# A change to a kernel

A Trainium2 kernel in raw Bass. Each change is traced through the code before it is run; then its result is given, and at the end why.

## The inputs

The reference program's inputs, by name, type and shape:

~~~text
x: float32 [32, 128, 2048]
cond_128: float32 [32, 128]
fside_S_0: float32 [128]
L0_cond_weight: float32 [128, 32, 9]
L0_cond_c_weight: float32 [128, 128]
L1_cond_W0: float32 [128, 128]
L1_cond_b0: float32 [128]
L1_cond_W1: float32 [128, 128]
L1_cond_b1: float32 [128]
L1_cond_W2: float32 [128, 8]
L1_cond_b2: float32 [8]
L1_cond_weight: float32 [8, 128, 128, 1]
L1_cond_bias_k: float32 [8, 128]
L2_cond_weight: float32 [128, 32, 9]
L2_cond_c_weight: float32 [128, 128]
L3_cond_W0: float32 [128, 128]
L3_cond_b0: float32 [128]
L3_cond_W1: float32 [128, 128]
L3_cond_b1: float32 [128]
L3_cond_W2: float32 [128, 8]
L3_cond_b2: float32 [8]
L3_cond_weight: float32 [8, 128, 128, 1]
L3_cond_bias_k: float32 [8, 128]
~~~

## The kernel

This version passes the check below. Lines that stand in the diff are not repeated here, as marked.

~~~python
from contextlib import ExitStack
# ... lines 2 to 10 stand in the diff
G = 4
CG = P // G
K = 9
PH = P // CG
N = L // PH
NE = 8
REACH = 3
# ... lines 18 to 23 stand in the diff
        def sb(name, shape, dt=F32):
            return ctx.enter_context(nc.sbuf_tensor(name, shape, dt))
        def sem(name):
            return ctx.enter_context(nc.semaphore(name))
        cond_t = sb("cond_t", [P, NB])
# ... lines 29 to 34 stand in the diff
        w2 = [sb(f"w2_{l}", [P, NE]) for l in range(2)]
        b0 = [sb(f"b0_{l}", [P, 1]) for l in range(2)]
# ... lines 37 to 42 stand in the diff
        top = [sb(f"top{l}", [NB, 1]) for l in range(2)]
        expo = [sb(f"expo{l}", [NB, NE]) for l in range(2)]
        total = [sb(f"total{l}", [NB, 1]) for l in range(2)]
        att = [sb(f"att{l}", [NB, NE]) for l in range(2)]
        att_diag = [sb(f"att_diag{l}", [NB, NB, NE]) for l in range(2)]
# ... lines 48 to 101 stand in the diff
            def load_x(b, s):
                sp.dma_start(x_in[s][:], t["x"][bass.ds(b, 1), :, :].rearrange("b c l -> (b c) l")
                             ).then_inc(x_loaded[s], 16)
            def move_x(i, s):
# ... lines 106 to 122 stand in the diff
                    for s in range(NS):
                        move_x(i + 1, s)
                for s in range(NS):
                    b = sample(i, s)
# ... lines 127 to 138 stand in the diff
            for s in range(NS):
# ... lines 140 to 155 stand in the diff
                half, n = NE // 2, 1
                while half:
                    pool.wait_ge(pool_step, done + n)
# ... lines 159 to 342 stand in the diff
    by_group = w.reshape(G, CG, CG, K)
    for p in range(PH):
        for q in range(PH):
            for m in range(REACH):
                tap = PH * (m - 1) + p - q + K // 2
                if 0 <= tap < K:
                    t[p, :, :, q, m, :] = by_group[:, :, :, tap].transpose(2, 0, 1)
    return t.reshape(P, G, PH, REACH, CG)
def kernel(**inputs):
    import numpy as np
    import concourse.bacc as bacc
    from concourse.bass_utils import run_bass_kernel_spmd
    a = {k: np.asarray(v) for k, v in inputs.items()}
    lay = {"x": a["x"], "cond_t": a["cond_128"].T, "fside": a["fside_S_0"].reshape(P, 1),
           "eye": np.eye(P, dtype=np.float32)}
# ... lines 358 to 369 stand in the diff
         for k, v in lay.items()}
    out = nc.dram_tensor("out", (NB, P, L), F32, kind="ExternalOutput").ap()
    build(nc, t, out)
    r = run_bass_kernel_spmd(nc, [{f"in_{k}": v for k, v in lay.items()}], core_ids=[0])
    return r.results[0]["out"]
~~~

## The check

Each version is built for the chip and then run in the instruction-level simulator with its race detector on. The run must end, and the outputs must be finite and agree with the reference within bounds. A version can fail by a data race, a semaphore race, a deadlock, NaN or inf, wrong values, a read of memory that it has not written, or a refusal by the build. The simulator fills memory that was never written with NaN and refuses most reads of bytes that still belong to an earlier tile.

## Change 1, to the kernel above

~~~diff
--- before.py
+++ after.py
@@ -2,9 +2,12 @@
 import concourse.bass as bass
 from concourse import mybir
 F32 = mybir.dt.float32
+F16 = mybir.dt.float16
+I32 = mybir.dt.int32
 ALU = mybir.AluOpType
 ACT = mybir.ActivationFunctionType
 AX = mybir.AxisListType
+MAX = bass.bass_isa.ReduceOp.max
 P = 128
 NB = 32
 L = 2048
@@ -18,6 +21,18 @@
 NS = 2
 PAIRS = NB // NS
 MOVES = PH * G
+HI, LO = 0, 1
+PASSES = ((HI, HI), (HI, LO), (LO, HI))
+EXPONENT = 0x7F800000
+VALUE_TOP = 2.0 ** 14
+WEIGHT_TOP = 2.0 ** 13
+TINY = 2.0 ** -60
+S_X, S_MIX0, S_CONV1, S_MIX1, S_OUT, S_MORE = 0, 1, 2, 3, 4, 5
+NSC = S_MORE + G - 1
+B_CONV = (0, 2)
+B_MIX0 = (1, 4, 5, 6)
+B_MIX1 = 3
+NBIAS = NSC - 1
 def build(nc, t, out):
     ctx = ExitStack()
     with ctx:
@@ -29,6 +44,7 @@
         eye = sb("eye_sb", [P, P])
         fside = sb("fside_sb", [P, 1])
         toep = [sb(f"toep{l}", [P, G, PH, REACH, CG]) for l in range(2)]
+        conv_rows = [sb(f"conv_rows{l}", [P, CG * K]) for l in range(2)]
         cw_t = [sb(f"cw_t{l}", [P, P]) for l in range(2)]
         w0 = [sb(f"w0_{l}", [P, P]) for l in range(2)]
         w1 = [sb(f"w1_{l}", [P, P]) for l in range(2)]
@@ -37,6 +53,7 @@
         b1 = [sb(f"b1_{l}", [P, 1]) for l in range(2)]
         b2 = [sb(f"b2_{l}", [NB, NE]) for l in range(2)]
         experts = [sb(f"experts{l}", [P, NE, P]) for l in range(2)]
+        expert_rows = sb("expert_rows", [P, NE, P])
         bias_k = [sb(f"bias_k{l}", [NE, P]) for l in range(2)]
         hid = [sb(f"hid{l}", [P, 2, NB]) for l in range(2)]
         logit = [sb(f"logit{l}", [NB, NE]) for l in range(2)]
@@ -48,54 +65,88 @@
         att_t = [sb(f"att_t{l}", [NE, NB]) for l in range(2)]
         ones = sb("ones", [NB, P])
         att_all = [sb(f"att_all{l}", [P, NB, NE]) for l in range(2)]
-        biases = sb("biases", [P, NB, 3 + G])
-        bias_now = [sb(f"bias_now{s}", [P, 3 + G]) for s in range(NS)]
+        eye_scaled = [sb(f"eye_scaled{l}", [P, P]) for l in range(2)]
+        toep_half = [sb(f"toep_half{l}", [P, 2, G, PH, REACH, CG], F16) for l in range(2)]
+        biases = sb("biases", [P, NB, NBIAS])
+        row_top = sb("row_top", [P, NE])
+        toep_max = sb("toep_max", [P, 2])
+        stats = sb("stats", [P, 9])
+        stats_all = sb("stats_all", [P, 9])
+        weight_scale = sb("weight_scale", [P, 4])
+        weight_undo = sb("weight_undo", [P, 4])
+        grow = sb("grow", [P, NSC])
+        shift = sb("shift", [P, NSC])
         x_in = [sb(f"x_in{s}", [P, L]) for s in range(NS)]
-        x_ph = [sb(f"x_ph{s}", [P, PH, N]) for s in range(NS)]
-        conv_in = [[sb(f"conv_in{l}_{s}", [P, G, N + 2]) for s in range(NS)] for l in range(2)]
-        mix_in = [[sb(f"mix_in{l}_{s}", [P, PH, N]) for s in range(NS)] for l in range(2)]
+        x_max = [sb(f"x_max{s}", [P, 1]) for s in range(NS)]
+        x_all = [sb(f"x_all{s}", [P, 1]) for s in range(NS)]
+        bound = [sb(f"bound{s}", [P, NSC]) for s in range(NS)]
+        power = [sb(f"power{s}", [P, NSC]) for s in range(NS)]
+        scale = [sb(f"scale{s}", [P, NSC]) for s in range(NS)]
+        factor = [sb(f"factor{s}", [P, 4]) for s in range(NS)]
+        affine_next = [sb(f"affine_next{s}", [P, 4 + NBIAS]) for s in range(NS)]
+        affine = [sb(f"affine{s}", [P, 4 + NBIAS]) for s in range(NS)]
+        x_ph = [sb(f"x_ph{s}", [P, 2, PH, N], F16) for s in range(NS)]
+        conv_in = [[sb(f"conv_in{l}_{s}", [P, 2, G, N + 2], F16) for s in range(NS)] for l in range(2)]
+        mix_in = [[sb(f"mix_in{l}_{s}", [P, 2, PH, N], F16) for s in range(NS)] for l in range(2)]
+        value = [sb(f"value{s}", [P, 4, N]) for s in range(NS)]
         y_out = [sb(f"y_out{s}", [P, L]) for s in range(NS)]
         prod = [sb(f"prod{l}", [P, NE, P]) for l in range(2)]
-        mat = [[sb(f"mat{l}_{s}", [P, P]) for s in range(NS)] for l in range(2)]
+        mat = [sb(f"mat{l}", [P, P]) for l in range(2)]
+        mat_half = [[sb(f"mat_half{l}_{s}", [P, 2, P], F16) for s in range(NS)] for l in range(2)]
         banks = [ctx.enter_context(nc.psum_tensor(f"bank{i}", [P, N], F32)) for i in range(8)]
-        loads = []
-        loads.append((cond_t, t["cond_t"]))
+        load_toep = [(toep[0], t["toep0"]), (eye, t["eye"])]
+        load_router = [(cond_t, t["cond_t"])]
         for l in range(2):
-            loads += [(w0[l], t[f"w0_{l}"]), (b0[l], t[f"b0_{l}"]), (w1[l], t[f"w1_{l}"]),
-                      (b1[l], t[f"b1_{l}"]), (w2[l], t[f"w2_{l}"]), (b2[l], t[f"b2_{l}"]),
-                      (bias_k[l], t[f"bias_k{l}"]), (cw_t[l], t[f"cw_t{l}"])]
-        loads += [(eye, t["eye"]), (fside, t["fside"])]
-        for l in range(2):
-            loads += [(toep[l], t[f"toep{l}"]), (experts[l], t[f"experts{l}"])]
-        ALL = 16 * len(loads)
-        consts = sem("consts")
+            load_router += [(w0[l], t[f"w0_{l}"]), (b0[l], t[f"b0_{l}"]), (w1[l], t[f"w1_{l}"]),
+                            (b1[l], t[f"b1_{l}"]), (w2[l], t[f"w2_{l}"]), (b2[l], t[f"b2_{l}"]),
+                            (bias_k[l], t[f"bias_k{l}"]), (cw_t[l], t[f"cw_t{l}"])]
+        load_router += [(fside, t["fside"])]
+        load_rest = [(experts[0], t["experts0"]), (toep[1], t["toep1"]), (experts[1], t["experts1"]),
+                     (conv_rows[0], t["conv_rows0"]), (conv_rows[1], t["conv_rows1"]),
+                     (expert_rows, t["expert_rows"])]
+        toep_loaded = sem("toep_loaded")
+        router_loaded = sem("router_loaded")
+        rest_loaded = sem("rest_loaded")
+        TOEP, ROUTER, REST = 16 * len(load_toep), 16 * len(load_router), 16 * len(load_rest)
         x_loaded = [sem(f"x_loaded{s}") for s in range(NS)]
+        x_max_ready = sem("x_max_ready")
+        x_all_ready = sem("x_all_ready")
+        x_scale_ready = sem("x_scale_ready")
+        x_high = sem("x_high")
         x_split = sem("x_split")
         x_moved = [sem(f"x_moved{s}") for s in range(NS)]
-        conv_done = [sem(f"conv_done{l}") for l in range(2)]
-        mix_done = [sem(f"mix_done{l}") for l in range(2)]
-        mix_in_ready = [sem(f"mix_in_ready{l}") for l in range(2)]
-        conv1_in_ready = sem("conv1_in_ready")
+        affine_ready = sem("affine_ready")
+        product = [sem(f"product{k}") for k in range(4)]
+        valued = [sem(f"valued{k}") for k in range(3)]
+        split = [sem(f"split{k}") for k in range(3)]
         y_ready = sem("y_ready")
         y_stored = [sem(f"y_stored{s}") for s in range(NS)]
         mat_ready = [sem(f"mat_ready{l}") for l in range(2)]
         pool_step = sem("pool_step")
         dve_step = sem("dve_step")
-        act_step = sem("act_step")
-        s_z = sem("mlp_product")
-        s_h = sem("hidden_ready")
-        s_att = sem("att_stage")
-        s_pe = sem("setup_product")
-        setup_dve = sem("setup_dve")
-        bias_ready = sem("bias_ready")
+        ones_ready = sem("ones_ready")
+        borders_zero = sem("borders_zero")
+        toep_max_ready = sem("toep_max_ready")
+        toep_max_all = sem("toep_max_all")
+        toep_ready = sem("toep_ready")
+        stats_ready = sem("stats_ready")
+        stats_reduced = sem("stats_reduced")
+        att_all_ready = sem("att_all_ready")
+        router_product = sem("router_product")
+        router_hidden = sem("router_hidden")
+        logit_ready = sem("logit_ready")
+        exp_ready = sem("exp_ready")
+        att_ready = sem("att_ready")
+        att_t_ready = sem("att_t_ready")
+        spread_product = sem("spread_product")
+        conv_bias_product = sem("conv_bias_product")
+        mix_bias_product = sem("mix_bias_product")
         def sample(i, s):
             return i * NS + s
-        def bias(s, col):
-            return bias_now[s][:, col:col + 1]
-        def each_pair(eng, body):
-            with eng.Fori(0, PAIRS - 1) as i:
-                body(i, False)
-            body(PAIRS - 1, True)
+        def repeats(i):
+            return not isinstance(i, int) or i > 0
+        def layer_input(k, s):
+            return conv_in[1][s][:, :, :, 1:N + 1] if k == 1 else mix_in[k // 2][s][:]
         block = ctx.enter_context(nc.Block())
         @block.sync
         def _(sp):
@@ -106,17 +157,17 @@
                 sp.wait_ge(x_split, sample(i, s) + 1)
                 for p in range(PH):
                     for g in range(G):
-                        sp.dma_start(conv_in[0][s][CG * p:CG * (p + 1), g, 1:N + 1],
-                                     x_ph[s][CG * g:CG * (g + 1), p, :]).then_inc(x_moved[s], 16)
+                        sp.dma_start(conv_in[0][s][CG * p:CG * (p + 1), :, g, 1:N + 1],
+                                     x_ph[s][CG * g:CG * (g + 1), :, p, :]).then_inc(x_moved[s], 16)
             for s in range(NS):
                 load_x(s, s)
-            for dst, src in loads:
-                sp.dma_start(dst[:], src).then_inc(consts, 16)
-            sp.wait_ge(setup_dve, 1)
+            for dst, src in load_toep:
+                sp.dma_start(dst[:], src).then_inc(toep_loaded, 16)
+            for dst, src in load_rest:
+                sp.dma_start(dst[:], src).then_inc(rest_loaded, 16)
+            sp.wait_ge(borders_zero, 1)
             for s in range(NS):
                 move_x(0, s)
-            for s in range(NS):
-                sp.wait_ge(x_split, s + 1)
                 load_x(NS + s, s)
             def pair(i, last):
                 if not last:
@@ -127,12 +178,9 @@
                     sp.wait_ge(y_ready, PH * (b + 1))
                     sp.dma_start(out[bass.ds(b, 1), :, :].rearrange("b c l -> (b c) l"), y_out[s][:]
                                  ).then_inc(y_stored[s], 16)
-            def body(i, last):
-                pair(i, last)
             with sp.Fori(0, PAIRS - 2) as i:
                 pair(i, False)
                 for s in range(NS):
-                    sp.wait_ge(x_split, sample(i + 1, s) + 1)
                     load_x(sample(i + 2, s), s)
             pair(PAIRS - 2, False)
             pair(PAIRS - 1, True)
@@ -140,16 +188,16 @@
                 sp.wait_ge(y_stored[s], 16 * PAIRS)
         @block.gpsimd
         def _(pool):
-            nc.gpsimd.memset(ones[:], 1.0).then_inc(pool_step, 1)
-            pool.wait_ge(s_att, 6)
-            pool.wait_ge(consts, ALL)
-            STEPS = 4
-            def mix_matrix(l, i, s, first):
-                b = sample(i, s)
-                done = (b * 2 + l) * STEPS + 1
-                if not first:
-                    pool.wait_ge(mix_done[l], PH * (b - NS + 1))
-                if s or not first:
+            SUMS = 5
+            def all_reduce(i, s):
+                b = sample(i, s)
+                pool.wait_ge(x_max_ready, b + 1)
+                pool.wait_ge(ones_ready, 1)
+                nc.gpsimd.partition_all_reduce(x_all[s][:], x_max[s][:], P, MAX).then_inc(x_all_ready, 1)
+            def mix_matrix(l, i, s):
+                b = sample(i, s)
+                done = (b * 2 + l) * SUMS
+                if s or repeats(i):
                     pool.wait_ge(mat_ready[l], b)
                 weight = att_all[l][:, bass.ds(b, 1), :].rearrange("p b k -> p (b k)").unsqueeze(2).broadcast_to([P, NE, P])
                 nc.gpsimd.tensor_tensor(prod[l][:], experts[l][:], weight, ALU.mult).then_inc(pool_step, 1)
@@ -159,184 +207,342 @@
                     nc.gpsimd.tensor_tensor(prod[l][:, 0:half, :], prod[l][:, 0:half, :],
                                             prod[l][:, half:2 * half, :], ALU.add).then_inc(pool_step, 1)
                     half, n = half // 2, n + 1
+                if repeats(i):
+                    pool.wait_ge(product[2 * l + 1], PH * (b - NS + 1))
                 pool.wait_ge(pool_step, done + n)
-                nc.gpsimd.tensor_tensor(mat[l][s][:], prod[l][:, 0, :], eye[:], ALU.add
+                nc.gpsimd.tensor_tensor(mat_half[l][s][:, HI, :], prod[l][:, 0, :], eye_scaled[l][:], ALU.add)
+                nc.gpsimd.tensor_tensor(mat[l][:], prod[l][:, 0, :], eye_scaled[l][:], ALU.add).then_inc(pool_step, 1)
+                pool.wait_ge(pool_step, done + n + 1)
+                nc.gpsimd.tensor_tensor(mat_half[l][s][:, LO, :], mat[l][:], mat_half[l][s][:, HI, :], ALU.subtract
                                         ).then_inc(mat_ready[l], 1)
-            for s in range(NS):
+            nc.gpsimd.memset(ones[:], 1.0).then_inc(ones_ready, 1)
+            all_reduce(0, 0)
+            pool.wait_ge(toep_max_ready, 1)
+            nc.gpsimd.partition_all_reduce(toep_max[:, 1:2], toep_max[:, 0:1], P, MAX).then_inc(toep_max_all, 1)
+            all_reduce(0, 1)
+            pool.wait_ge(stats_ready, 1)
+            nc.gpsimd.partition_all_reduce(stats_all[:], stats[:], P, MAX).then_inc(stats_reduced, 1)
+            pool.wait_ge(att_all_ready, 1)
+            for l in range(2):
+                for s in range(NS):
+                    mix_matrix(l, 0, s)
+            with pool.Fori(1, PAIRS) as i:
+                for s in range(NS):
+                    all_reduce(i, s)
                 for l in range(2):
-                    mix_matrix(l, 0, s, True)
-            with pool.Fori(1, PAIRS) as i:
-                for s in range(NS):
-                    for l in range(2):
-                        mix_matrix(l, i, s, False)
+                    for s in range(NS):
+                        mix_matrix(l, i, s)
         @block.scalar
         def _(act):
-            def split_x(i, s, earlier):
-                b = sample(i, s)
-                act.wait_ge(x_loaded[s], 16 * (i + 1))
-                if earlier:
+            def high_x(i, s):
+                b = sample(i, s)
+                act.wait_ge(x_scale_ready, b + 1)
+                if repeats(i):
                     act.wait_ge(x_moved[s], 16 * MOVES * i)
-                nc.scalar.activation(x_ph[s][:], x_in[s][:].rearrange("c (n p) -> c p n", p=PH),
-                                     ACT.Copy).then_inc(x_split, 1)
+                nc.scalar.activation(x_ph[s][:, HI, :, :], x_in[s][:].rearrange("c (n p) -> c p n", p=PH),
+                                     ACT.Identity, scale=scale[s][:, S_X:S_X + 1]).then_inc(x_high, 1)
+            def evacuate(k, i, s):
+                b = sample(i, s)
+                for q in range(4):
+                    act.wait_ge(product[k], 4 * b + q + 1)
+                    if k < 3:
+                        dst, done = value[s][:, q, :], valued[k]
+                    else:
+                        dst, done = y_out[s][:].rearrange("c (n p) -> c p n", p=PH)[:, q, :], y_ready
+                    col = 4 + (B_CONV[0], B_MIX0[q], B_CONV[1], B_MIX1)[k]
+                    nc.scalar.activation(dst, banks[4 * s + q][:], ACT.Identity, bias=affine[s][:, col:col + 1],
+                                         scale=affine[s][:, k:k + 1]).then_inc(done, 1)
+            for dst, src in load_router:
+                act.dma_start(dst[:], src).then_inc(router_loaded, 16)
+            act.wait_ge(router_loaded, ROUTER)
+            for l in range(2):
+                act.wait_ge(router_product, l + 1)
+                nc.scalar.activation(hid[l][:, 0, :], banks[4 + l][:, 0:NB], ACT.Gelu, bias=b0[l][:]).then_inc(router_hidden, 1)
+            for l in range(2):
+                act.wait_ge(router_product, l + 3)
+                nc.scalar.activation(hid[l][:, 1, :], banks[4 + l][:, NB:2 * NB], ACT.Gelu, bias=b1[l][:]).then_inc(router_hidden, 1)
             for s in range(NS):
-                split_x(0, s, False)
-            act.wait_ge(consts, ALL)
-            for l in range(2):
-                act.wait_ge(s_z, l + 1)
-                nc.scalar.activation(hid[l][:, 0, :], banks[l][:, 0:NB], ACT.Gelu, bias=b0[l][:]).then_inc(s_h, 1)
-            for l in range(2):
-                act.wait_ge(s_z, l + 3)
-                nc.scalar.activation(hid[l][:, 1, :], banks[l][:, NB:2 * NB], ACT.Gelu, bias=b1[l][:]).then_inc(s_h, 1)
-            for l in range(2):
-                act.wait_ge(s_att, l + 1)
-                nc.scalar.activation(expo[l][:], logit[l][:], ACT.Exp, accum_out=total[l][:]).then_inc(act_step, 1)
+                high_x(0, s)
+            for l in range(2):
+                act.wait_ge(logit_ready, l + 1)
+                nc.scalar.activation(expo[l][:], logit[l][:], ACT.Exp, accum_out=total[l][:]).then_inc(exp_ready, 1)
             def body(i, last):
-                act.wait_ge(bias_ready, sample(i, NS))
-                for l in range(2):
-                    for s in range(NS):
-                        b = sample(i, s)
-                        for q in range(PH):
-                            act.wait_ge(conv_done[l], PH * b + q + 1)
-                            nc.scalar.activation(mix_in[l][s][:, q, :], banks[PH * s + q][:], ACT.Identity,
-                                                 bias=bias(s, 0 if l == 0 else 1 + G)).then_inc(mix_in_ready[l], 1)
-                    if l == 0 and not last:
-                        for s in range(NS):
-                            split_x(i + 1, s, True)
-            act.wait_ge(setup_dve, 2)
-            each_pair(act, body)
+                act.wait_ge(affine_ready, sample(i, NS))
+                for s in range(NS):
+                    evacuate(0, i, s)
+                for s in range(NS):
+                    evacuate(1, i, s)
+                for s in range(NS):
+                    if not last:
+                        high_x(i + 1, s)
+                    evacuate(2, i, s)
+                for s in range(NS):
+                    if repeats(i):
+                        act.wait_ge(y_stored[s], 16 * i)
+                    evacuate(3, i, s)
+            body(0, False)
+            with act.Fori(1, PAIRS - 1) as i:
+                body(i, False)
+            body(PAIRS - 1, True)
         @block.vector
         def _(dve):
-            count = [0]
-            def step(ins):
-                count[0] += 1
+            before, made = [0], [0]
+            PER_TURN = 3 * NS * 4 + NS * 2 + NS * 5
+            def step(ins, i=0):
+                made[0] += 1
                 ins.then_inc(dve_step, 1)
-                dve.wait_ge(dve_step, count[0])
-            for l in range(2):
-                for s in range(NS):
-                    nc.vector.memset(conv_in[l][s][:, :, 0:1], 0.0)
-                    last = nc.vector.memset(conv_in[l][s][:, :, N + 1:N + 2], 0.0)
-            last.then_inc(setup_dve, 1)
-            dve.wait_ge(consts, ALL)
-            for l in range(2):
+                dve.wait_ge(dve_step, before[0] + made[0] + PER_TURN * i)
+            def largest_x(i, s):
+                dve.wait_ge(x_loaded[s], 16 * (i + 1))
+                nc.vector.tensor_reduce(x_max[s][:], x_in[s][:], AX.X, ALU.max, apply_absolute_value=True
+                                        ).then_inc(x_max_ready, 1)
+            def scale_x(i, s, turn):
+                dve.wait_ge(x_all_ready, sample(i, s) + 1)
+                step(nc.vector.tensor_scalar(bound[s][:, S_X:S_X + 1], x_all[s][:], 1 / VALUE_TOP, TINY, ALU.mult, ALU.max), turn)
+                step(nc.vector.tensor_scalar(power[s][:, S_X:S_X + 1].bitcast(I32), bound[s][:, S_X:S_X + 1].bitcast(I32),
+                                             EXPONENT, None, ALU.bitwise_and), turn)
+                nc.vector.reciprocal(scale[s][:, S_X:S_X + 1], power[s][:, S_X:S_X + 1]).then_inc(x_scale_ready, 1)
+            def low_x(i, s):
+                dve.wait_ge(x_high, sample(i, s) + 1)
+                nc.vector.scalar_tensor_tensor(x_ph[s][:, LO, :, :], x_in[s][:].rearrange("c (n p) -> c p n", p=PH),
+                                               scale[s][:, S_X:S_X + 1], x_ph[s][:, HI, :, :], ALU.mult, ALU.subtract
+                                               ).then_inc(x_split, 1)
+            def scale_values(i, s, turn):
+                b = sample(i, s)
+                rest = slice(S_X + 1, NSC)
+                step(nc.vector.scalar_tensor_tensor(bound[s][:, rest], grow[:, rest], bound[s][:, S_X:S_X + 1],
+                                                    shift[:, rest], ALU.mult, ALU.add), turn)
+                step(nc.vector.tensor_scalar(power[s][:, rest].bitcast(I32), bound[s][:, rest].bitcast(I32), EXPONENT,
+                                             None, ALU.bitwise_and), turn)
+                step(nc.vector.reciprocal(scale[s][:, rest], power[s][:, rest]), turn)
+                step(nc.vector.tensor_tensor(factor[s][:], power[s][:, 0:4], weight_undo[:], ALU.mult), turn)
+                nc.vector.tensor_tensor(affine_next[s][:, 0:4], scale[s][:, 1:5], factor[s][:], ALU.mult)
+                step(nc.vector.tensor_tensor(affine_next[s][:, 4:4 + NBIAS], scale[s][:, rest],
+                                             biases[:, bass.ds(b, 1), :].rearrange("p b c -> p (b c)"), ALU.mult), turn)
+            def halve(k, i, s):
+                b = sample(i, s)
+                for q in range(4):
+                    dve.wait_ge(valued[k], 4 * b + q + 1)
+                    step(nc.vector.tensor_copy(layer_input(k, s)[:, HI, q, :], value[s][:, q, :]), i)
+                    nc.vector.tensor_tensor(layer_input(k, s)[:, LO, q, :], value[s][:, q, :],
+                                            layer_input(k, s)[:, HI, q, :], ALU.subtract).then_inc(split[k], 1)
+            def halve_toep(l):
+                high, low = (toep_half[l][:, h].rearrange("p g q m c -> p (g q m c)") for h in (HI, LO))
+                whole = toep[l][:].rearrange("p g q m c -> p (g q m c)")
+                by = weight_scale[:, 2 * l:2 * l + 1]
+                step(nc.vector.tensor_scalar(high, whole, by, None, ALU.mult))
+                nc.vector.scalar_tensor_tensor(low, whole, by, high, ALU.mult, ALU.subtract).then_inc(toep_ready, 1)
+            def add_residual(l):
                 for g in range(G):
                     own = toep[l][:, g, :, 1, :]
-                    step(nc.vector.tensor_tensor(own, own, eye[:].rearrange("p (q i) -> p q i", q=PH), ALU.add))
-            for l in range(2):
-                dve.wait_ge(s_z, l + 5)
-                step(nc.vector.tensor_tensor(logit[l][:], banks[l][0:NB, 128:128 + NE], b2[l][:], ALU.add))
+                    ins = nc.vector.tensor_tensor(own, own, eye[:].rearrange("p (q i) -> p q i", q=PH), ALU.add)
+                step(ins)
+            for l in range(2):
+                for s in range(NS):
+                    nc.vector.memset(conv_in[l][s][:, :, :, 0:1], 0.0)
+                    last = nc.vector.memset(conv_in[l][s][:, :, :, N + 1:N + 2], 0.0)
+            last.then_inc(borders_zero, 1)
+            largest_x(0, 0)
+            dve.wait_ge(toep_loaded, TOEP)
+            add_residual(0)
+            nc.vector.tensor_reduce(toep_max[:, 0:1], toep[0][:].rearrange("p g q m c -> p (g q m c)"), AX.X, ALU.max,
+                                    apply_absolute_value=True).then_inc(toep_max_ready, 1)
+            scale_x(0, 0, 0)
+            dve.wait_ge(toep_max_all, 1)
+            step(nc.vector.tensor_scalar(toep_max[:, 1:2], toep_max[:, 1:2], 1.0, 1 / WEIGHT_TOP, ALU.add, ALU.mult))
+            step(nc.vector.tensor_scalar(weight_undo[:, 0:1].bitcast(I32), toep_max[:, 1:2].bitcast(I32), EXPONENT, None,
+                                         ALU.bitwise_and))
+            step(nc.vector.reciprocal(weight_scale[:, 0:1], weight_undo[:, 0:1]))
+            halve_toep(0)
+            low_x(0, 0)
+            largest_x(0, 1)
+            dve.wait_ge(router_loaded, ROUTER)
+            for l in range(2):
+                dve.wait_ge(router_product, l + 5)
+                step(nc.vector.tensor_tensor(logit[l][:], banks[4 + l][0:NB, 128:128 + NE], b2[l][:], ALU.add))
                 step(nc.vector.tensor_reduce(top[l][:], logit[l][:], AX.X, ALU.max))
-                nc.vector.tensor_scalar(logit[l][:], logit[l][:], top[l][:], None, ALU.subtract).then_inc(s_att, 1)
-            for l in range(2):
-                dve.wait_ge(act_step, l + 1)
+                nc.vector.tensor_scalar(logit[l][:], logit[l][:], top[l][:], None, ALU.subtract).then_inc(logit_ready, 1)
+            scale_x(0, 1, 0)
+            low_x(0, 1)
+            for l in range(2):
+                dve.wait_ge(exp_ready, l + 1)
                 step(nc.vector.reciprocal(total[l][:], total[l][:]))
                 step(nc.vector.tensor_scalar(att[l][:], expo[l][:], total[l][:], None, ALU.mult))
                 nc.vector.tensor_tensor(att_diag[l][:], eye[0:NB, 0:NB].unsqueeze(2).broadcast_to([NB, NB, NE]),
-                                        att[l][:].unsqueeze(1).broadcast_to([NB, NB, NE]), ALU.mult).then_inc(s_att, 1)
-            for l in range(2):
-                dve.wait_ge(s_pe, l + 1)
-                nc.vector.tensor_copy(att_t[l][:], banks[2 + l][0:NE, 0:NB])
-                nc.vector.tensor_copy(att_all[l][:], banks[4 + l][:, 0:NB * NE].rearrange("p (b k) -> p b k", k=NE)
-                                      ).then_inc(s_att, 1)
-            dve.wait_ge(s_pe, 3)
-            for l, col in ((0, 0), (1, 1 + G)):
-                nc.vector.tensor_scalar(biases[:, :, col], banks[6][:, NB * l:NB * (l + 1)], fside[:], None, ALU.add)
-            dve.wait_ge(s_pe, 4)
-            nc.vector.tensor_copy(biases[:, :, 1:1 + G],
-                                  banks[7][:, 0:G * NB].rearrange("p (g b) -> p b g", g=G))
-            nc.vector.tensor_copy(biases[:, :, 2 + G], banks[7][:, G * NB:(G + 1) * NB]).then_inc(setup_dve, 1)
-            dve.wait_ge(setup_dve, 2)
+                                        att[l][:].unsqueeze(1).broadcast_to([NB, NB, NE]), ALU.mult).then_inc(att_ready, 1)
+            dve.wait_ge(rest_loaded, REST)
+            add_residual(1)
+            for col, a in ((0, experts[0][:].rearrange("p k o -> p (k o)")),
+                           (1, toep[1][:].rearrange("p g q m c -> p (g q m c)")),
+                           (2, experts[1][:].rearrange("p k o -> p (k o)"))):
+                nc.vector.tensor_reduce(stats[:, col:col + 1], a, AX.X, ALU.max, apply_absolute_value=True)
+            for col, a in ((3, conv_rows[0]), (5, conv_rows[1])):
+                nc.vector.tensor_reduce(stats[:, col:col + 1], a[:], AX.X, ALU.add, apply_absolute_value=True)
+            step(nc.vector.tensor_reduce(row_top[:], expert_rows[:], AX.X, ALU.add, apply_absolute_value=True))
+            nc.vector.tensor_reduce(stats[:, 4:5], row_top[:], AX.X, ALU.max)
+            dve.wait_ge(conv_bias_product, 1)
+            for l in range(2):
+                nc.vector.tensor_scalar(biases[:, :, B_CONV[l]], banks[6][:, NB * l:NB * (l + 1)], fside[:], None, ALU.add)
+            for l in range(2):
+                dve.wait_ge(spread_product, l + 1)
+                nc.vector.tensor_copy(att_t[l][:], banks[4 + l][0:NE, 160:160 + NB]).then_inc(att_t_ready, 1)
+            dve.wait_ge(mix_bias_product, 1)
+            for h in range(G):
+                nc.vector.tensor_copy(biases[:, :, B_MIX0[h]], banks[7][:, NB * h:NB * (h + 1)])
+            step(nc.vector.tensor_copy(biases[:, :, B_MIX1], banks[7][:, G * NB:(G + 1) * NB]))
+            for col, b in ((6, B_CONV[0]), (8, B_CONV[1])):
+                nc.vector.tensor_reduce(stats[:, col:col + 1], biases[:, :, b], AX.X, ALU.max, apply_absolute_value=True)
+            nc.vector.tensor_reduce(stats[:, 7:8], banks[7][:, 0:G * NB], AX.X, ALU.max, apply_absolute_value=True
+                                    ).then_inc(stats_ready, 1)
+            dve.wait_ge(stats_reduced, 1)
+            step(nc.vector.tensor_scalar(stats_all[:, 0:6], stats_all[:, 0:6], 1.0, None, ALU.add))
+            nc.vector.tensor_scalar(stats_all[:, 6:9], stats_all[:, 6:9], 1 / VALUE_TOP, None, ALU.mult)
+            step(nc.vector.tensor_scalar(stats_all[:, 0:3], stats_all[:, 0:3], 1 / WEIGHT_TOP, None, ALU.mult))
+            step(nc.vector.tensor_scalar(weight_undo[:, 1:4].bitcast(I32), stats_all[:, 0:3].bitcast(I32), EXPONENT, None,
+                                         ALU.bitwise_and))
+            step(nc.vector.reciprocal(weight_scale[:, 1:4], weight_undo[:, 1:4]))
+            for l in range(2):
+                by = weight_scale[:, 2 * l + 1:2 * l + 2]
+                nc.vector.tensor_scalar(eye_scaled[l][:], eye[:], by, None, ALU.mult)
+                last = nc.vector.tensor_scalar(att_all[l][:], banks[4 + l][:, 256:512].rearrange("p (b k) -> p b k", k=NE),
+                                               by, None, ALU.mult)
+            last.then_inc(att_all_ready, 1)
+            row0, row1, row2 = (stats_all[:, c:c + 1] for c in (3, 4, 5))
+            more = slice(S_MORE, NSC)
+            nc.vector.memset(grow[:, S_OUT:S_OUT + 1], 0.0)
+            nc.vector.memset(shift[:, S_OUT:S_OUT + 1], 1.0)
+            nc.vector.tensor_copy(grow[:, S_MIX0:S_MIX0 + 1], row0)
+            nc.vector.tensor_copy(shift[:, S_MIX0:S_MIX0 + 1], stats_all[:, 6:7])
+            nc.vector.tensor_tensor(grow[:, S_CONV1:S_CONV1 + 1], row0, row1, ALU.mult)
+            step(nc.vector.tensor_scalar(shift[:, S_CONV1:S_CONV1 + 1], stats_all[:, 6:7], row1, stats_all[:, 7:8],
+                                         ALU.mult, ALU.add))
+            nc.vector.tensor_tensor(grow[:, S_MIX1:S_MIX1 + 1], grow[:, S_CONV1:S_CONV1 + 1], row2, ALU.mult)
+            nc.vector.tensor_scalar(shift[:, S_MIX1:S_MIX1 + 1], shift[:, S_CONV1:S_CONV1 + 1], row2, stats_all[:, 8:9],
+                                    ALU.mult, ALU.add)
+            for a in (grow, shift):
+                last = nc.vector.tensor_copy(a[:, more], a[:, S_CONV1:S_CONV1 + 1].broadcast_to([P, G - 1]))
+            step(last)
+            for s in range(NS):
+                scale_values(0, s, 0)
+            halve_toep(1)
+            before[0], made[0] = made[0], 0
             def body(i, last):
-                if not isinstance(i, int):
-                    dve.wait_ge(y_ready, PH * sample(i, 0))
-                for s in range(NS):
-                    nc.vector.tensor_copy(bias_now[s][:], biases[:, bass.ds(sample(i, s), 1), :].rearrange(
-                        "p b c -> p (b c)")).then_inc(bias_ready, 1)
-                dve.wait_ge(bias_ready, sample(i, NS))
-                for s in range(NS):
-                    b = sample(i, s)
-                    for h in range(G):
-                        dve.wait_ge(mix_done[0], G * b + h + 1)
-                        nc.vector.tensor_scalar(conv_in[1][s][:, h, 1:N + 1], banks[PH * s + h][:],
-                                                bias(s, 1 + h), None, ALU.add).then_inc(conv1_in_ready, 1)
-                for s in range(NS):
-                    b = sample(i, s)
-                    dve.wait_ge(y_stored[s], 16 * i) if not isinstance(i, int) or i else None
-                    for q in range(PH):
-                        dve.wait_ge(mix_done[1], PH * b + q + 1)
-                        nc.vector.tensor_scalar(y_out[s][:].rearrange("c (n p) -> c p n", p=PH)[:, q, :],
-                                                banks[PH * s + q][:], bias(s, 2 + G), None, ALU.add
-                                                ).then_inc(y_ready, 1)
+                made[0] = 0
+                if repeats(i):
+                    dve.wait_ge(y_ready, 4 * sample(i, 0))
+                for s in range(NS):
+                    nc.vector.tensor_copy(affine[s][:], affine_next[s][:]).then_inc(affine_ready, 1)
+                for s in range(NS):
+                    halve(0, i, s)
+                if not last:
+                    for s in range(NS):
+                        largest_x(i + 1, s)
+                for s in range(NS):
+                    halve(1, i, s)
+                if not last:
+                    for s in range(NS):
+                        scale_x(i + 1, s, i)
+                for s in range(NS):
+                    halve(2, i, s)
+                    if not last:
+                        low_x(i + 1, s)
+                if not last:
+                    for s in range(NS):
+                        scale_values(i + 1, s, i)
+                    assert made[0] == PER_TURN
             body(0, False)
-            with dve.Fori(1, PAIRS) as i:
+            with dve.Fori(1, PAIRS - 1) as i:
                 body(i, False)
+            body(PAIRS - 1, True)
         @block.tensor
         def _(pe):
-            pe.wait_ge(consts, ALL)
-            for l in range(2):
-                nc.tensor.matmul(banks[l][:, 0:NB], w0[l][:], cond_t[:], start=True, stop=True).then_inc(s_z, 1)
-            for l in range(2):
-                pe.wait_ge(s_h, l + 1)
-                nc.tensor.matmul(banks[l][:, NB:2 * NB], w1[l][:], hid[l][:, 0, :], start=True, stop=True).then_inc(s_z, 1)
-            for l in range(2):
-                pe.wait_ge(s_h, l + 3)
-                nc.tensor.matmul(banks[l][0:NB, 128:128 + NE], hid[l][:, 1, :], w2[l][:], start=True, stop=True).then_inc(s_z, 1)
-            pe.wait_ge(pool_step, 1)
-            for l in range(2):
-                pe.wait_ge(s_att, l + 3)
-                nc.tensor.matmul(banks[2 + l][0:NE, 0:NB], att[l][:], eye[0:NB, 0:NB], start=True, stop=True)
-                nc.tensor.matmul(banks[4 + l][:, 0:NB * NE], ones[:], att_diag[l][:].rearrange("p b k -> p (b k)"),
-                                 start=True, stop=True).then_inc(s_pe, 1)
+            def conv_bank(l, s, q):
+                bank = banks[4 * s + q]
+                n = 0
+                for m in range(REACH):
+                    for w, x in PASSES:
+                        for g in range(G):
+                            last = nc.tensor.matmul(bank[CG * g:CG * (g + 1), :], toep_half[l][:, w, g, q, m, :],
+                                                    conv_in[l][s][:, x, g, m:m + N], start=n == 0,
+                                                    stop=n == REACH * len(PASSES) - 1, tile_position=(0, CG * g))
+                        n += 1
+                last.then_inc(product[2 * l], 1)
+            def conv(l, i, s):
+                b = sample(i, s)
+                if l == 0:
+                    pe.wait_ge(x_moved[s], 16 * MOVES * (i + 1))
+                else:
+                    pe.wait_ge(split[1], 4 * (b + 1))
+                for q in range(PH):
+                    if l == 0 and repeats(i):
+                        pe.wait_ge(y_ready, 4 * (b - NS) + q + 1)
+                    conv_bank(l, s, q)
+            def mix(l, i, s):
+                b = sample(i, s)
+                pe.wait_ge(mat_ready[l], b + 1)
+                pe.wait_ge(split[2 * l], 4 * (b + 1))
+                for h in range(G):
+                    bank = banks[4 * s + h]
+                    for n, (w, x) in enumerate(PASSES):
+                        flags = dict(start=n == 0, stop=n == len(PASSES) - 1)
+                        if l == 0:
+                            for p in range(PH):
+                                last = nc.tensor.matmul(bank[CG * p:CG * (p + 1), :],
+                                                        mat_half[0][s][:, w, CG * h:CG * (h + 1)],
+                                                        mix_in[0][s][:, x, p, :], tile_position=(0, CG * p), **flags)
+                        else:
+                            last = nc.tensor.matmul(bank[:], mat_half[1][s][:, w, :], mix_in[1][s][:, x, h, :], **flags)
+                    last.then_inc(product[2 * l + 1], 1)
+            pe.wait_ge(router_loaded, ROUTER)
+            for l in range(2):
+                nc.tensor.matmul(banks[4 + l][:, 0:NB], w0[l][:], cond_t[:], start=True, stop=True).then_inc(router_product, 1)
             for l in range(2):
                 last = nc.tensor.matmul(banks[6][:, NB * l:NB * (l + 1)], cw_t[l][:], cond_t[:], start=True, stop=True)
-            last.then_inc(s_pe, 1)
-            pe.wait_ge(s_att, 6)
+            last.then_inc(conv_bias_product, 1)
+            for l in range(2):
+                pe.wait_ge(router_hidden, l + 1)
+                nc.tensor.matmul(banks[4 + l][:, NB:2 * NB], w1[l][:], hid[l][:, 0, :], start=True, stop=True
+                                 ).then_inc(router_product, 1)
+            for l in range(2):
+                pe.wait_ge(router_hidden, l + 3)
+                nc.tensor.matmul(banks[4 + l][0:NB, 128:128 + NE], hid[l][:, 1, :], w2[l][:], start=True, stop=True
+                                 ).then_inc(router_product, 1)
+            pe.wait_ge(borders_zero, 1)
+            pe.wait_ge(toep_ready, 1)
+            pe.wait_ge(x_moved[0], 16 * MOVES)
+            conv_bank(0, 0, 0)
+            pe.wait_ge(toep_loaded, TOEP)
+            pe.wait_ge(ones_ready, 1)
+            for l in range(2):
+                pe.wait_ge(att_ready, l + 1)
+                nc.tensor.matmul(banks[4 + l][0:NE, 160:160 + NB], att[l][:], eye[0:NB, 0:NB], start=True, stop=True)
+                nc.tensor.matmul(banks[4 + l][:, 256:512], ones[:], att_diag[l][:].rearrange("p b k -> p (b k)"),
+                                 start=True, stop=True).then_inc(spread_product, 1)
+            conv_bank(0, 0, 1)
+            conv_bank(0, 0, 2)
+            pe.wait_ge(att_t_ready, 2)
             for h in range(G):
                 for p in range(PH):
                     nc.tensor.matmul(banks[7][CG * p:CG * (p + 1), NB * h:NB * (h + 1)],
                                      bias_k[0][:, CG * h:CG * (h + 1)], att_t[0][:], start=True, stop=True,
                                      tile_position=(0, CG * p))
             nc.tensor.matmul(banks[7][:, G * NB:(G + 1) * NB], bias_k[1][:], att_t[1][:], start=True, stop=True
-                             ).then_inc(s_pe, 1)
-            pe.wait_ge(setup_dve, 2)
-            def conv(l, i, s, earlier):
-                b = sample(i, s)
-                if l == 0:
-                    pe.wait_ge(x_moved[s], 16 * MOVES * (i + 1))
-                else:
-                    pe.wait_ge(conv1_in_ready, G * (b + 1))
-                for q in range(PH):
-                    bank = banks[PH * s + q]
-                    if l == 0 and earlier:
-                        pe.wait_ge(y_ready, PH * (b - NS) + q + 1)
-                    for m in range(REACH):
-                        for g in range(G):
-                            last = nc.tensor.matmul(bank[CG * g:CG * (g + 1), :], toep[l][:, g, q, m, :],
-                                                    conv_in[l][s][:, g, m:m + N], start=m == 0, stop=m == REACH - 1,
-                                                    tile_position=(0, CG * g))
-                    last.then_inc(conv_done[l], 1)
-            def mix(l, i, s):
-                b = sample(i, s)
-                pe.wait_ge(mat_ready[l], b + 1)
-                pe.wait_ge(mix_in_ready[l], PH * (b + 1))
-                for h in range(G):
-                    bank = banks[PH * s + h]
-                    if l == 0:
-                        for p in range(PH):
-                            last = nc.tensor.matmul(bank[CG * p:CG * (p + 1), :], mat[0][s][:, CG * h:CG * (h + 1)],
-                                                    mix_in[0][s][:, p, :], start=True, stop=True,
-                                                    tile_position=(0, CG * p))
-                    else:
-                        last = nc.tensor.matmul(bank[:], mat[1][s][:], mix_in[1][s][:, h, :], start=True, stop=True)
-                    last.then_inc(mix_done[l], 1)
-            def body(i, earlier):
+                             ).then_inc(mix_bias_product, 1)
+            conv_bank(0, 0, 3)
+            pe.wait_ge(att_all_ready, 1)
+            conv(0, 0, 1)
+            def body(i, first):
                 for l in range(2):
-                    for s in range(NS):
-                        conv(l, i, s, earlier)
+                    if l or not first:
+                        if l:
+                            pe.wait_ge(toep_ready, 2)
+                        for s in range(NS):
+                            conv(l, i, s)
                     for s in range(NS):
                         mix(l, i, s)
-            body(0, False)
+            body(0, True)
             with pe.Fori(1, PAIRS) as i:
-                body(i, True)
+                body(i, False)
 def toeplitz(w):
     import numpy as np
     t = np.zeros((PH, CG, G, PH, REACH, CG), w.dtype)
@@ -358,12 +564,14 @@
     for l in range(2):
         conv, mix = f"L{2 * l}_cond_", f"L{2 * l + 1}_cond_"
         lay[f"toep{l}"] = toeplitz(a[conv + "weight"])
+        lay[f"conv_rows{l}"] = a[conv + "weight"].reshape(P, CG * K)
         lay[f"cw_t{l}"] = a[conv + "c_weight"].T
         lay[f"w0_{l}"], lay[f"w1_{l}"], lay[f"w2_{l}"] = a[mix + "W0"], a[mix + "W1"], a[mix + "W2"]
         lay[f"b0_{l}"], lay[f"b1_{l}"] = a[mix + "b0"].reshape(P, 1), a[mix + "b1"].reshape(P, 1)
         lay[f"b2_{l}"] = np.broadcast_to(a[mix + "b2"], (NB, NE))
         lay[f"experts{l}"] = a[mix + "weight"][..., 0].transpose(2, 0, 1)
         lay[f"bias_k{l}"] = a[mix + "bias_k"]
+    lay["expert_rows"] = a["L1_cond_weight"][..., 0].transpose(1, 0, 2)
     lay = {k: np.ascontiguousarray(v) for k, v in lay.items()}
     nc = bacc.Bacc("TRN2", target_bir_lowering=False, num_devices=1)
     t = {k: nc.dram_tensor(f"in_{k}", v.shape, mybir.dt.from_np(v.dtype), kind="ExternalInput").ap()
~~~

### Trace

1. The diff, hunk by hunk.
   - Header and constants: adds F16, I32, MAX, PASSES, the S_ columns (NSC = 8, NBIAS = 7) and B_CONV, B_MIX0, B_MIX1.
   - SBUF: adds conv_rows, expert_rows, eye_scaled, toep_half, stats, scale tables and value. x_ph, conv_in and mix_in become F16 high/low pairs. mat is one buffer per layer, and mat_half is per layer and slot.
   - Semaphores: consts splits into toep_loaded, router_loaded and rest_loaded. product, valued and split are added, and ones_ready takes the memset's increment.
   - SP: loads are reordered, and moves carry both halves.
   - Pool: all_reduce is added, mix_matrix has one more step, SUMS = 5, and the order of calls changes.
   - ACT: issues the router loads, scales the high part and evacuates all banks.
   - DVE: maxima, scales, residuals, halving, and a step count with PER_TURN.
   - PE: three fp16 passes, with set-up interleaved with conv_bank.
   - Host: conv_rows and expert_rows.

2. Space. The large items per partition are toep 12288, toep_half 12288, experts with expert_rows 12288, x_in 16384, x_ph 16384, conv_in 4 × 8224 = 32896, mix_in 32768, value 16384, y_out 16384 and prod 8192. With the small ones the sum is about 195000 bytes. The Trainium skill's SBUF page gives about 208 KiB usable, so it fits with over 15 KiB spare.

3. Set-up order across engines: is there a cycle? PE needs `router_loaded` first, and ACT issues those loads before anything else. The two Gelu rounds need only router_product 1 to 4. ACT then does high_x(0, 0), which needs x_scale_ready 1. DVE gives it after `largest_x(0, 0)` and Pool's all_reduce(0, 0). Pool next needs toep_max_ready, which DVE issues before scale_x(0, 0). DVE then waits toep_max_all, halves toep0, and low_x(0, 0) waits x_high 1. SP moves x, x_moved[0] reaches 256, and conv_bank(0, 0, 0) runs. The logits need router_product 5 and 6, which PE issued before conv_bank. Every wait is fed.

4. Later set-up. PE's spread matmuls need att_ready, which DVE raises before it waits for rest_loaded. DVE's att_t copies raise att_t_ready to 2, PE makes the bank 7 biases, and mix_bias_product lets DVE finish stats. Pool reduces them, DVE scales att_all and raises `att_all_ready`. No cycle closes here. Banks 4 to 7 stay unused by conv until PE waits for att_all_ready, and that follows DVE's last read of them.

5. DVE reads after its own writes. The VectorE page warns that its drain does not make these safe. add_residual puts a step on the last of four disjoint writes. scale_x steps bound and power, and the scale read in low_x comes back through x_high. In the stats chain, columns 6:9 are written before a later step, and shift's S_CONV1 column is stepped before S_MIX1 reads it. PER_TURN = 24 + 4 + 10 = 38. A full body makes 24 halve steps, 4 scale_x steps and 10 scale_values steps, so that count agrees.

6. Arithmetic. x / power is below 2 · 2^14 = 32768, under the fp16 limit. Weights stay below 2^14. affine column k is scale[k+1] · power[k] · weight_undo[k], with k = 3 meeting S_OUT where grow is 0 and shift is 1. Bias columns 0 to 6 meet scale columns 1 to 7, which match mix0, conv1, mix1, out and the three copies. No fault shows.

7. Pool's own count. Do the waits in mix_matrix follow the new order of calls? The lines are:
   `done = (b * 2 + l) * SUMS`
   `pool.wait_ge(pool_step, done + n)`
   One call increments pool_step once for the multiply, three times for halves 4, 2 and 1, and once for mat. That makes 5, equal to SUMS. The memset now increments ones_ready, so a base of 0 is right.

8. The formula ranks calls as s outer, l inner. The issuing lines are `for l in range(2):` then `for s in range(NS):` then `mix_matrix(l, 0, s)`.
   - Call (l 0, s 0): b = 0, done = 0. The waits are 1, 2, 3, 4 and 5, all met in turn, and pool_step ends at 5.
   - Call (l 0, s 1): b = 1, done = (2 + 0) · 5 = 10. `mat_ready[0]` is waited for at 1 and is met. The multiply raises pool_step to 6. The first loop wait asks for 10 + 1 = 11.

9. Can anything else raise pool_step? The all_reduce calls increment x_all_ready, toep_max_all and stats_reduced. The final subtract increments mat_ready. No other engine's printed line names pool_step. Pool is the only source, its queue is in order, and it stands at that wait, so the value stays 6 for ever.

10. Would a later order have recovered? In a middle turn, i = 5, the true starts are 100, 105, 110 and 115, while the formula gives 100, 110, 105 and 115. The second call is again five too high. The trouble is in every turn, and the first turn already stops.

11. What follows downstream. mat_ready[0] stays at 1 and mat_ready[1] at 0. PE finishes conv(0, 0, 1), then mix(0, 0, 0) with mat_ready[0] ≥ 1. In mix(0, 0, 1), `pe.wait_ge(mat_ready[l], b + 1)` asks for 2 and never passes. ACT stops at product[1], DVE at valued[1] for sample 1 at the latest, and SP at y_ready.

12. Remaining places. value[s] is rewritten only after split[k] of its sample, through PE. x_ph's high part waits for x_moved. x_in is reloaded after x_split. affine is rewritten after y_ready of both slots. mat_half[l][s] is rewritten only after product[2l + 1] of the previous turn. The new low-half moves write conv_in[0] only after valued[2] of the previous turn, through low_x. None gives a race ahead of the stop. How the builder encodes the integer EXPONENT immediate or accepts partition_all_reduce is not printed, and the Trainium skill does not say for this builder.

13. Weighing. The one fault found is certain on every schedule: the second mix_matrix call waits for pool_step 11 while the count can only be 6. It is met in set-up, before any output is stored. A build refusal over an unseen rule is the only rival, and nothing printed supports it. The forecast is a hang.

Verdict before the run: it deadlocks (chance of passing: 2 in 100).

### Result

The version deadlocked.

~~~text
DeadlockException: Deadlock detected!
simulate(): machine quiescent with 33 timeline(s) still parked — deadlock:
  core 0 I-111: parked on SemWait { wait: SyncWait { sync_type: semaphore, id: 109, ant_name: Some("x_split"), wait_mode: sem_ge_reg, wait_value: None, wait_reg: Some("SP_tmp_108") }, receive_overhead_ns: 0 }
  core 0 I-1792: parked on SemWait { wait: SyncWait { sync_type: semaphore, id: 126, ant_name: Some("mat_ready0"), wait_mode: sem_ge_imm, wait_value: Some(2), wait_reg: None }, receive_overhead_ns: 12 }
  core 0 I-259: parked on SemWait { wait: SyncWait { sync_type: semaphore, id: 128, ant_name: Some("pool_step"), wait_mode: sem_ge_imm, wait_value: Some(11), wait_reg: None }, receive_overhead_ns: 35 }
[cut]
~~~

## Trying a fix

Steps 7 to 9 found it. I-259 is Pool parked on pool_step at 11, the second mix_matrix call asking 10 + 1 while the count is 6. I-1792, mat_ready0 at 2, is PE behind it. The base must rank calls l outer, s inner.

~~~diff
--- before.py
+++ after.py
@@ -197,5 +197,5 @@
             def mix_matrix(l, i, s):
                 b = sample(i, s)
-                done = (b * 2 + l) * SUMS
+                done = ((i * 2 + l) * NS + s) * SUMS
                 if s or repeats(i):
                     pool.wait_ge(mat_ready[l], b)
~~~

With the new base the four calls of turn 0 start at 0, 5, 10 and 15, and each later turn adds 20, so every wait equals the increments already issued. The issue order and all other counts stay as they are; mat_ready, product, valued and split follow sample order already. The remaining risk is a fault in the steady turns or in the fp16 scaling that the early stop hid. Chance of passing: 80 in 100.

The patched version passed the check.

The run confirms the recounted base: every turn completes and the outputs agree with the reference, so no second fault appeared behind the stop. The patched version was not run on a chip. The patch cures the fault, adds no order and gives up no part of the change. Another place to mend is the order of issue: putting `for s in range(NS):` outside `for l in range(2):` at both sites would suit the old formula; no run tested that.

## Why change 1 failed

The rule comes from the code: a counted wait must ask for the count that `pool_step` reaches with the increment it depends on. A count that no increment still to come can reach is never met, and a lower one does not cover that increment. The kernel before the change issued `mix_matrix` with s outer and l inner, and that order protected the same expression, with STEPS = 4 and a memset adding 1. Change 1 swapped the loops and kept the ranking.

A chip would hang too (not run): the Trainium skill's page on debugging hangs lists unsatisfiable semaphore waits as a cause, and no increment is left to come.

The trace in hindsight. The forecast was right, and steps 7 to 9 decided it. Step 10's middle turn recounts correctly as 100, 105, 110, 115 against 100, 110, 105, 115.

Step 11 is false in "SP at y_ready". SP runs `move_x(i + 1, s)` first and waits there for x_split at 3. The count is 2, because `low_x` of the next turn comes only after `halve(2, i, s)`. The message shows I-111 on x_split.

Step 12 left open how the builder takes the integer EXPONENT and `partition_all_reduce`. The build accepted both, and the patched version keeps both.

To carry over. When a change reorders calls whose waits use a running count computed from the loop indices, recompute the count for each call of one turn in the new order, and the step from turn to turn, and compare them with the increments really issued.
